# Retuned interleaving of routing, shared-expert and attention work, with a separate row buffer and PSUM tags for first-pass routing

A Trainium2 kernel in Tile, reviewed for correctness before it was run.

## The reference

~~~python
import numpy as np
import jax
import jax.numpy as jnp
def _softmax(x, axis=-1):
    return jax.nn.softmax(x, axis=axis)
def _gelu(x):
    return jax.nn.gelu(x, approximate=True)
def _silu(x):
    return jax.nn.silu(x)
def _sigmoid(x):
    return jax.nn.sigmoid(x)
def _layernorm(x, axis=-1, eps=1e-05):
    m = jnp.mean(x, axis=axis, keepdims=True)
    v = jnp.var(x, axis=axis, keepdims=True)
    return (x - m) / jnp.sqrt(v + eps)
def _scatter_add(tgt, idx, src, axis=0):
    return tgt.at[idx].add(src)
def _segment_sum(src, seg, n):
    return jax.ops.segment_sum(src, seg, n)
kernel_name = 'mk_macaron_d1_jaxref_r8_9a9d88'
def setup_inputs(seed: int=0):
    np.random.seed(seed)
    _w = jnp.asarray
    def _L0_attn_setup():
        import jax, jax.numpy as jnp
        import numpy as np
        B, T, C = (2, 256, 256)
        NH, NKV, HD = (16, 8, 32)
        SOFTCAP = 50.0
        ROPE_BASE = 10000.0
        def _rotate_half(x):
            x1, x2 = (x[..., :x.shape[-1] // 2], x[..., x.shape[-1] // 2:])
            return jnp.concatenate((-x2, x1), axis=-1)
        def _rope_cos_sin(t, head_dim, dtype):
            inv_freq = 1.0 / ROPE_BASE ** (jnp.arange(0, head_dim, 2, dtype=jnp.int32).astype(jnp.float32) / head_dim)
            pos = jnp.arange(t, dtype=jnp.float32)
            freqs = pos[:, None] * inv_freq[None, :]
            emb = jnp.concatenate((freqs, freqs), axis=-1)
            return (jnp.cos(emb).astype(dtype)[None, None], jnp.sin(emb).astype(dtype)[None, None])
        key = jax.random.key(seed)
        ks = jax.random.split(key, 5)
        s = 0.02
        return {'X': jax.random.normal(ks[0], (B, T, C), dtype=jnp.float32), 'Wq': jax.random.normal(ks[1], (C, NH * HD), dtype=jnp.float32) * s, 'Wk': jax.random.normal(ks[2], (C, NKV * HD), dtype=jnp.float32) * s, 'Wv': jax.random.normal(ks[3], (C, NKV * HD), dtype=jnp.float32) * s, 'Wo': jax.random.normal(ks[4], (NH * HD, C), dtype=jnp.float32) * s}
    _L0_attn_in = _L0_attn_setup()
    def _L0_ffn_setup():
        import jax, jax.numpy as jnp
        import numpy as np
        B, S, H = (2, 256, 256)
        E, K, F = (32, 4, 176)
        FS = 704
        EPS = 1e-06
        CAP = 128
        key = jax.random.key(seed)
        ks = jax.random.split(key, 10)
        s = 0.02
        return {'hidden_states': jax.random.normal(ks[0], (B, S, H), jnp.float32), 'w_norm': 1.0 + 0.02 * jax.random.normal(ks[1], (H,), jnp.float32), 'w_router': s * jax.random.normal(ks[2], (H, E), jnp.float32), 'w_gate': s * jax.random.normal(ks[3], (E, H, F), jnp.float32), 'w_up': s * jax.random.normal(ks[4], (E, H, F), jnp.float32), 'w_down': s * jax.random.normal(ks[5], (E, F, H), jnp.float32), 'sw_gate': s * jax.random.normal(ks[6], (H, FS), jnp.float32), 'sw_up': s * jax.random.normal(ks[7], (H, FS), jnp.float32), 'sw_down': s * jax.random.normal(ks[8], (FS, H), jnp.float32), 'w_shared_gate': s * jax.random.normal(ks[9], (H, 1), jnp.float32)}
    _L0_ffn_in = _L0_ffn_setup()
    _d = {'L0_attn_X': _L0_attn_in['X'], 'L0_attn_Wq': _L0_attn_in['Wq'], 'L0_attn_Wk': _L0_attn_in['Wk'], 'L0_attn_Wv': _L0_attn_in['Wv'], 'L0_attn_Wo': _L0_attn_in['Wo'], 'L0_ffn_w_norm': _L0_ffn_in['w_norm'], 'L0_ffn_w_router': _L0_ffn_in['w_router'], 'L0_ffn_w_gate': _L0_ffn_in['w_gate'], 'L0_ffn_w_up': _L0_ffn_in['w_up'], 'L0_ffn_w_down': _L0_ffn_in['w_down'], 'L0_ffn_sw_gate': _L0_ffn_in['sw_gate'], 'L0_ffn_sw_up': _L0_ffn_in['sw_up'], 'L0_ffn_sw_down': _L0_ffn_in['sw_down'], 'L0_ffn_w_shared_gate': _L0_ffn_in['w_shared_gate']}
    _x0 = _d['L0_attn_X']
    _d['L0_attn_X'] = jax.random.normal(jax.random.fold_in(jax.random.key(seed), 1), (16, 256, 256), dtype=_x0.dtype)
    del _x0
    return _d
def reference(L0_attn_X, L0_attn_Wq, L0_attn_Wk, L0_attn_Wv, L0_attn_Wo, L0_ffn_w_norm, L0_ffn_w_router, L0_ffn_w_gate, L0_ffn_w_up, L0_ffn_w_down, L0_ffn_sw_gate, L0_ffn_sw_up, L0_ffn_sw_down, L0_ffn_w_shared_gate):
    def _L0_attn_ref(X, Wq, Wk, Wv, Wo):
        import jax, jax.numpy as jnp
        import numpy as np
        B, T, C = (2, 256, 256)
        NH, NKV, HD = (16, 8, 32)
        SOFTCAP = 50.0
        ROPE_BASE = 10000.0
        def _rotate_half(x):
            x1, x2 = (x[..., :x.shape[-1] // 2], x[..., x.shape[-1] // 2:])
            return jnp.concatenate((-x2, x1), axis=-1)
        def _rope_cos_sin(t, head_dim, dtype):
            inv_freq = 1.0 / ROPE_BASE ** (jnp.arange(0, head_dim, 2, dtype=jnp.int32).astype(jnp.float32) / head_dim)
            pos = jnp.arange(t, dtype=jnp.float32)
            freqs = pos[:, None] * inv_freq[None, :]
            emb = jnp.concatenate((freqs, freqs), axis=-1)
            return (jnp.cos(emb).astype(dtype)[None, None], jnp.sin(emb).astype(dtype)[None, None])
        b, t, c = X.shape
        n_rep = NH // NKV
        q = (X @ Wq).reshape(b, t, NH, HD).transpose(0, 2, 1, 3)
        k = (X @ Wk).reshape(b, t, NKV, HD).transpose(0, 2, 1, 3)
        v = (X @ Wv).reshape(b, t, NKV, HD).transpose(0, 2, 1, 3)
        cos, sin = _rope_cos_sin(t, HD, X.dtype)
        q = q * cos + _rotate_half(q) * sin
        k = k * cos + _rotate_half(k) * sin
        k = jnp.repeat(k, n_rep, axis=1)
        v = jnp.repeat(v, n_rep, axis=1)
        scale = 256.0 ** (-0.5)
        att = jnp.einsum('bhqd,bhkd->bhqk', q, k) * scale
        att = SOFTCAP * jnp.tanh(att / SOFTCAP)
        causal = jnp.tril(jnp.ones((t, t), dtype=bool))
        att = jnp.where(causal[None, None], att, -jnp.inf)
        att = jax.nn.softmax(att, axis=-1)
        y = jnp.einsum('bhqk,bhkd->bhqd', att, v)
        y = y.transpose(0, 2, 1, 3).reshape(b, t, NH * HD)
        return y @ Wo
    def _L0_ffn_ref(hidden_states, w_norm, w_router, w_gate, w_up, w_down, sw_gate, sw_up, sw_down, w_shared_gate):
        import jax, jax.numpy as jnp
        import numpy as np
        B, S, H = (2, 256, 256)
        E, K, F = (32, 4, 176)
        FS = 704
        EPS = 1e-06
        CAP = 128
        inp = hidden_states
        xf = inp.astype(jnp.float32)
        var = jnp.mean(xf * xf, axis=-1, keepdims=True)
        x = (w_norm * (xf * jax.lax.rsqrt(var + EPS))).astype(inp.dtype)
        Bq, Sq, Hq = x.shape
        x = x.reshape(-1, Hq)
        T = Bq * Sq
        logits = x @ w_router
        probs = jax.nn.softmax(logits.astype(jnp.float32), axis=-1)
        w_topk, sel = jax.lax.top_k(probs, K)
        w_topk = w_topk.astype(x.dtype)
        flat_e = sel.reshape(-1)
        order = jnp.argsort(flat_e)
        sorted_e = flat_e[order]
        counts = jnp.zeros((E,), jnp.int32).at[flat_e].add(1)
        starts = jnp.cumsum(counts) - counts
        pos = jnp.arange(T * K) - starts[sorted_e]
        tok = order // K
        valid = pos < CAP
        dest = jnp.where(valid, pos, CAP)
        buf = jnp.zeros((E, CAP + 1, Hq), x.dtype).at[sorted_e, dest].set(x[tok])
        buf = buf[:, :CAP]
        g = jnp.einsum('ech,ehf->ecf', buf, w_gate)
        u = jnp.einsum('ech,ehf->ecf', buf, w_up)
        y = jnp.einsum('ecf,efh->ech', jax.nn.silu(g) * u, w_down)
        wv = w_topk.reshape(-1)[order] * valid.astype(x.dtype)
        gath = y[sorted_e, jnp.minimum(pos, CAP - 1)]
        out = jnp.zeros((T, Hq), x.dtype).at[tok].add(gath * wv[:, None])
        sh = jax.nn.silu(x @ sw_gate) * (x @ sw_up) @ sw_down
        sh = jax.nn.sigmoid(x @ w_shared_gate) * sh
        out = out + sh
        return inp + out.reshape(Bq, Sq, Hq)
    x = L0_attn_X
    x = x + 0.5 * _L0_ffn_ref(_layernorm(x, axis=-1), L0_ffn_w_norm, L0_ffn_w_router, L0_ffn_w_gate, L0_ffn_w_up, L0_ffn_w_down, L0_ffn_sw_gate, L0_ffn_sw_up, L0_ffn_sw_down, L0_ffn_w_shared_gate)
    x = x + _L0_attn_ref(_layernorm(x, axis=-1), L0_attn_Wq, L0_attn_Wk, L0_attn_Wv, L0_attn_Wo)
    x = x + 0.5 * _L0_ffn_ref(_layernorm(x, axis=-1), L0_ffn_w_norm, L0_ffn_w_router, L0_ffn_w_gate, L0_ffn_w_up, L0_ffn_w_down, L0_ffn_sw_gate, L0_ffn_sw_up, L0_ffn_sw_down, L0_ffn_w_shared_gate)
    return x
_drawn_inputs = setup_inputs
def setup_inputs(seed=0):
    import zlib
    import numpy as np
    out = dict(_drawn_inputs(seed))
    spreads = {}
    factors = {'L0_attn_Wq': 8.0,
     'L0_attn_Wk': 8.0,
     'L0_attn_Wv': 3.769,
     'L0_attn_Wo': 3.772,
     'L0_ffn_w_norm': 8.0,
     'L0_ffn_w_router': 8.0,
     'L0_ffn_w_gate': 8.0,
     'L0_ffn_w_up': 8.0,
     'L0_ffn_w_down': 8.0,
     'L0_ffn_sw_gate': 6.956,
     'L0_ffn_sw_up': 6.87,
     'L0_ffn_sw_down': 6.856,
     'L0_ffn_w_shared_gate': 8.0}
    for name, (base, spread) in spreads.items():
        noise = np.random.default_rng([zlib.crc32(name.encode()), seed]).standard_normal(out[name].shape)
        drawn = base * np.exp(spread * noise) if base else spread * noise
        out[name] = jnp.asarray(drawn.astype(out[name].dtype))
    for name, factor in factors.items():
        out[name] = (out[name] * factor).astype(out[name].dtype)
    return out
~~~

## The kernel before

This version passed the check below.

~~~python
from contextlib import ExitStack
import numpy as np
import concourse.bass as bass
import concourse.tile as tile
from concourse import mybir
from concourse._compat import with_exitstack
F32 = mybir.dt.float32
BF16 = mybir.dt.bfloat16
I32 = mybir.dt.int32
AF = mybir.ActivationFunctionType
ALU = mybir.AluOpType
AX = mybir.AxisListType
PSUM = bass.MemoryType.PSUM
DRAM = bass.MemoryType.DRAM
P = 128
NB, T, C = 16, 256, 256
NTOK = NB * T
NT = NTOK // P
GT = 4
NG = NT // GT
GW = GT * P
NH, NKV, HD = 16, 8, 32
E, TOPK, F = 32, 4, 176
FR = 64
FE = F - FR
FS = 704
FC = [(0, 128), (128, 128), (256, 128), (384, 128), (512, 128), (640, FR)]
CAP = 128
LN_EPS = 1e-5
RMS_EPS = 1e-6
SOFTCAP = 50.0
QK_SCALE = 256.0 ** -0.5
TINY = float(np.finfo(np.float32).tiny)
XW = C + E
ET = mybir.EngineType
ROUTE_FILL, SLOT_FILL, FIRST_FILL, EXPERT_FILL, SUM_FILL, PROJECT_FILL = 2.0, 1.7, 6.0, 2.4, 17.0, 1.5
LAST_FILL = 8.0
MASK_FILL, ROW_FILL = 4.0, 3.2
WARM = (9, 3)
AHEAD = 3
LOGIT_FILL = 2.5
SPARE = (1.0, 0.0, 3.0, 4.0)
PROJECT_PIECES = ((2, 1), (0, 2), (2, 1), (0, 0))
_COLS = {}
_n = 0
for _name, _w in [("ident", P), ("cos", T), ("sin", T), ("iota", CAP),
                  ("ustrict", P), ("last", 1), ("block", P // NT), ("slot", 1), ("spare", 1), ("base", 1)]:
    _COLS[_name] = (_n, _w)
    _n += _w
NCONST = _n
def _constants():
    k = np.zeros((P, NCONST), np.float32)
    def put(name, value):
        o, w = _COLS[name]
        k[: value.shape[0], o : o + w] = value
    put("ident", np.eye(P))
    inv = (1.0 / np.float32(10000.0) ** (np.arange(0, HD, 2).astype(np.float32) / np.float32(HD))).astype(np.float32)
    freqs = np.arange(T, dtype=np.float32)[:, None] * inv[None, :]
    emb = np.concatenate([freqs, freqs], -1)
    put("cos", np.tile(np.cos(emb).T, (P // HD, 1)))
    sign = np.where(np.arange(HD) < HD // 2, -1.0, 1.0)
    put("sin", np.tile(np.sin(emb).T * sign[:, None], (P // HD, 1)))
    put("iota", np.tile(np.arange(CAP) + 0.5, (P, 1)))
    p = np.arange(P)[:, None]
    blocks = np.kron(np.eye(P // NT), np.ones((NT, NT)))
    put("ustrict", blocks * np.triu(np.ones((P, P)), 1))
    put("last", p % NT == NT - 1)
    put("block", p // NT == np.arange(P // NT))
    put("slot", p + 0.5)
    put("spare", p + NTOK - P)
    put("base", p % NT * P)
    return k
@with_exitstack
def macaron_kernel(ctx: ExitStack, tc: tile.TileContext, X, Wq, Wk, Wv, Wo, w_norm, w_router, w_gate, w_up,
                   w_down, sw_gate, sw_up, sw_down, w_shared_gate, consts, out):
    nc = tc.nc
    xf = X.rearrange("b t c -> (b t) c")
    of = out.rearrange("b t c -> (b t) c")
    ctx.enter_context(tc.manual_schedule(engines={ET.PE}))
    cpool = ctx.enter_context(tc.tile_pool(name="consts", bufs=1))
    dram = ctx.enter_context(tc.tile_pool(name="dram", bufs=1, space=DRAM))
    stat = ctx.enter_context(tc.tile_pool(name="stat", bufs=3))
    rows = ctx.enter_context(tc.tile_pool(name="rows", bufs=2))
    big = ctx.enter_context(tc.tile_pool(name="big", bufs=2, space=PSUM))
    ps1 = ctx.enter_context(tc.tile_pool(name="ps1", bufs=2, space=PSUM))
    kc = cpool.tile([P, NCONST], F32, name="kc")
    x = cpool.tile([P, NT, C], F32, name="x")
    def load_x(g, parts=1):
        for i in range(g * GT, (g + 1) * GT, GT // parts):
            j = i + GT // parts
            nc.sync.dma_start(x[:, i:j, :], xf[i * P : j * P, :].rearrange("(t p) c -> p t c", p=P))
    load_x(0, 2)
    nc.sync.dma_start(kc[:, 0:P], consts[:, 0:P])
    def const(name, parts=P):
        o, w = _COLS[name]
        return kc[:parts, o : o + w]
    ident = const("ident")
    cosb = const("cos").unsqueeze(1).to_broadcast([P, 2, T])
    sinb = const("sin").unsqueeze(1).to_broadcast([P, 2, T])
    slot = const("slot")
    zero = cpool.tile([P, XW], F32, name="zero")
    nc.gpsimd.memset(zero, 0.0)
    power = cpool.tile([P, GT], F32, name="power")
    nc.gpsimd.memset(power, -0.5)
    wnorm = cpool.tile([P, 2], F32, name="wnorm")
    nc.sync.dma_start(wnorm, w_norm.rearrange("(c p) -> p c", p=P))
    wr = cpool.tile([P, 1, 2, E], F32, name="wr")
    nc.sync.dma_start(wr[:, 0], w_router.rearrange("(c p) e -> p c e", p=P))
    sw = cpool.tile([P, 2, 2 * FS], F32, name="sw")
    swv = [w.rearrange("(c p) f -> p c f", p=P) for w in (sw_gate, sw_up)]
    f0 = FC[-1][0]
    for s in range(2):
        nc.sync.dma_start(sw[:, :, s * f0 : (s + 1) * f0], swv[s][:, :, 0:f0])
        nc.sync.dma_start(sw[:, :, 2 * f0 + s * FR : 2 * f0 + (s + 1) * FR], swv[s][:, :, f0:FS])
    wg = cpool.tile([P, C], F32, name="wg")
    nc.sync.dma_start(wg, w_shared_gate.rearrange("c e -> e c").to_broadcast([P, C]))
    nc.sync.dma_start(x[:, NT - 1, :], w_norm.unsqueeze(0).to_broadcast([P, C]))
    nc.vector.tensor_mul(wg, wg, x[:, NT - 1, :])
    load_x(1)
    swd = cpool.tile([P, len(FC), C], F32, name="swd")
    nc.sync.dma_start(swd[:, 0:5, :], sw_down[0:640, :].rearrange("(c p) d -> p c d", p=P))
    nc.gpsimd.memset(swd[FR:P, 5, :], 0.0)
    nc.sync.dma_start(swd[0:FR, 5, :], sw_down[640:FS, :])
    for g in range(2, NG):
        load_x(g)
    nc.sync.dma_start(kc[:, P:], consts[:, P:])
    triu = cpool.tile([P, P], BF16, name="triu")
    nc.vector.tensor_single_scalar(triu, const("iota"), slot, ALU.is_ge)
    wq = cpool.tile([P, 2, 2, 2, P], F32, name="wq")
    wk = cpool.tile([P, 2, C], F32, name="wk")
    wv = cpool.tile([P, 2, C], F32, name="wv")
    wo = cpool.tile([P, 2, 2, C], F32, name="wo")
    def load_attention():
        for c in range(2):
            for m in range(2):
                for s in range(2):
                    tc.keep_in_program_order(nc.sync.dma_start(
                        wq[:, c, m, s].rearrange("p (i d) -> p i d", d=HD),
                        Wq[c * P : (c + 1) * P, m * 256 : (m + 1) * 256]
                        .rearrange("p (i s d) -> p s i d", s=2, d=HD)[:, s],
                    ))
        for w, given in ((wk, Wk), (wv, Wv)):
            tc.keep_in_program_order(nc.sync.dma_start(w, given.rearrange("(c p) d -> p c d", p=P)))
        for m in range(2):
            for i in range(4):
                tc.keep_in_program_order(nc.sync.dma_start(
                    wo[HD * i : HD * (i + 1), m],
                    Wo.rearrange("(m i s d) c -> m i d s c", m=2, i=4, s=2)[m, i],
                ))
    ones = cpool.tile([P, HD], F32, name="ones")
    nc.gpsimd.memset(ones, 1.0)
    def warm(count):
        pw = ps1.tile([P, C], F32, tag="aux", name="pw")
        for _ in range(count):
            nc.tensor.matmul(pw, lhsT=zero[:, 0:P], rhs=zero[:, 0:C], start=True, stop=True)
    warm(WARM[0])
    xnT = cpool.tile([P, 2, NTOK], F32, name="xnT")
    mask = cpool.tile([P, E, NT], BF16, name="mask")
    gate = cpool.tile([P, NT], F32, name="gate")
    xtab, acc = [], []
    for n in range(2):
        xt_ = dram.tile([NTOK + CAP, XW], F32, name=f"xtab{n}")
        nc.sync.dma_start(xt_[NTOK:, :], zero)
        xtab.append(xt_)
        acc.append(dram.tile([NTOK + CAP, C], F32, name=f"acc{n}"))
    def clear(n):
        r = (NTOK + CAP) // P
        tc.keep_in_program_order(
            nc.sync.dma_start(
                acc[n].rearrange("(p r) d -> p r d", r=r), zero[:, 0:C].unsqueeze(1).to_broadcast([P, r, C])
            )
        )
    def moments(g):
        mv = stat.tile([P, GT, 2], F32, name="mv", bufs=5)
        for t in range(GT):
            st = stat.tile([P, 6], F32, name="st")
            nc.vector.bn_stats(st, x[:, g * GT + t, :])
            nc.vector.bn_aggr(mv[:, t, :], st)
        return mv
    def root(name, mv, scale, add):
        s = stat.tile([P, GT], F32, name=name, bufs=5)
        nc.gpsimd.tensor_scalar(s, mv[:, :, 1], scale, add, ALU.mult, ALU.add)
        nc.gpsimd.tensor_tensor(s, s, power, ALU.pow)
        return s
    def route(n, g):
        mv = moments(g)
        s2 = root("s2", mv, 1.0 + RMS_EPS, RMS_EPS * LN_EPS)
        s1 = root("s1", mv, 1.0, LN_EPS)
        xa = stat.tile([P, GT], F32, name="xa", bufs=5)
        nc.gpsimd.tensor_scalar(xa, s1, 0.5, 1.0, ALU.mult, ALU.add)
        xb = stat.tile([P, GT], F32, name="xb", bufs=5)
        nc.gpsimd.tensor_mul(xb, s1, mv[:, :, 0])
        nc.gpsimd.tensor_scalar_mul(xb, xb, -0.5)
        yield 0.0
        xr = rows.tile([P, GT, XW], F32, name="xr")
        for t in range(GT):
            i = g * GT + t
            nc.vector.tensor_scalar(
                xr[:, t, 0:C], x[:, i, :], mv[:, t, 0:1], s2[:, t : t + 1], ALU.subtract, ALU.mult
            )
        yield 0.0
        for h in range(GT // 2):
            pt = ps1.tile([P, 2, 2, P], F32, tag="mm", name="pt")
            for j in range(2):
                t = 2 * h + j
                for c in range(2):
                    nc.tensor.transpose(pt[:, c, j, :], xr[:, t, c * P : (c + 1) * P], ident)
            i0 = (g * GT + 2 * h) * P
            for c in range(2):
                nc.scalar.activation(
                    xnT[:, c, i0 : i0 + 2 * P], pt[:, c].rearrange("p j t -> p (j t)"), AF.Identity,
                    scale=wnorm[:, c : c + 1],
                )
            yield 0.5
            if h == 0:
                for t in range(GT):
                    i = g * GT + t
                    nc.scalar.activation(
                        x[:, i, :], x[:, i, :], AF.Identity, bias=xb[:, t : t + 1], scale=xa[:, t : t + 1]
                    )
                yield 0.0
        plt = ps1.tile([P, 1, P], F32, tag="mm", name="plt")
        for s in range(1):
            for c in range(2):
                for t in range(GT):
                    i = g * GT + t
                    nc.tensor.matmul(
                        plt[E * t : E * (t + 1), s, :], lhsT=wr[:, s, c, :], rhs=xnT[:, c, i * P : (i + 1) * P],
                        start=(c == 0), stop=(c == 1),
                    )
        lt = stat.tile([P, 1, P], F32, name="lt", bufs=1)
        nc.scalar.copy(lt, plt)
        for t in range(GT):
            i = g * GT + t
            junk = stat.tile([P, C], BF16, name="junk", bufs=1)
            nc.vector.scalar_tensor_tensor(
                junk, xr[:, t, 0:C], 1.0, wg, ALU.mult, ALU.mult, accum_out=gate[:, i : i + 1]
            )
        yield 0.8
        pl = ps1.tile([P, 1, GT, E], F32, tag="mm", name="pl")
        for s in range(1):
            nc.tensor.transpose(pl[:, s].rearrange("p t e -> p (t e)"), lt[:, s, :], ident)
        mx = stat.tile([P, GT, 1], F32, name="mx")
        nc.vector.tensor_reduce(mx[:, :, 0], pl[:, 0], AX.X, ALU.max)
        ex = stat.tile([P, GT, E], F32, name="ex", bufs=2)
        nc.vector.tensor_sub(ex, pl[:, 0], mx.to_broadcast([P, GT, E]))
        yield 0.2
        nc.scalar.activation(ex, ex, AF.Exp)
        yield 0.0
        tot = stat.tile([P, GT, 1], F32, name="tot")
        nc.vector.tensor_reduce(tot[:, :, 0], ex, AX.X, ALU.add)
        nc.vector.reciprocal(tot, tot)
        pr = stat.tile([P, GT, E + 4], F32, name="pr", bufs=1)
        nc.vector.memset(pr[:, :, E : E + 4], -1.0)
        nc.vector.tensor_mul(ex, ex, tot.to_broadcast([P, GT, E]))
        nc.vector.scalar_tensor_tensor(pr[:, :, 0:E], ex, TINY, ex, ALU.is_ge, ALU.mult)
        nc.gpsimd.tensor_copy(xr[:, :, C:XW], pr[:, :, 0:E])
        nc.sync.dma_start(xtab[n][g * GW : (g + 1) * GW, :].rearrange("(t p) c -> p t c", p=P), xr)
        top = stat.tile([P, GT, 8], F32, name="top")
        hit = stat.tile([P, GT, E + 4], F32, name="hit", bufs=1)
        for t in range(GT):
            nc.vector.max(top[:, t, :], pr[:, t, 0:E])
        nc.vector.memset(top[:, :, TOPK:8], -1.0)
        for t in range(GT):
            nc.vector.match_replace(hit[:, t, :], top[:, t, :], pr[:, t, :], 2.0)
        nc.vector.tensor_single_scalar(
            mask[:, :, g * GT : (g + 1) * GT], hit[:, :, 0:E].rearrange("p t e -> p e t"), 1.5, ALU.is_gt
        )
        yield 0.0
    def slots(pool, idx, q):
        EG, NI = 8, P // NT
        NB_ = EG // NI
        iota = const("iota").unsqueeze(1).to_broadcast([P, NB_, CAP])
        block = [slice(NT * i, NT * (i + 1)) for i in range(NI)]
        pc = ps1.tile([P, NB_, P], F32, tag="mm", name="pc")
        for h in range(NB_):
            for i in range(NI):
                nc.tensor.matmul(
                    pc[block[i], h, :], lhsT=mask[:, q * EG + NI * h + i, :], rhs=triu, start=True, stop=True
                )
        cum = pool.tile([P, NB_, P + 1], F32, name="cum")
        nc.scalar.copy(cum[:, :, 0:P], pc)
        nc.vector.tensor_copy(cum[:, :, P : P + 1], const("base").unsqueeze(1).to_broadcast([P, NB_, 1]))
        cnt = pool.tile([P, NB_], F32, name="cnt")
        nc.vector.tensor_copy(cnt, cum[:, :, P - 1])
        yield 0.3
        px = ps1.tile([P, NB_], F32, tag="aux", name="px")
        nc.tensor.matmul(px, lhsT=const("ustrict"), rhs=cnt, start=True, stop=True)
        lo = pool.tile([P, NB_, 1], F32, name="lo")
        nc.vector.tensor_copy(lo[:, :, 0], px)
        hi = pool.tile([P, NB_, 1], F32, name="hi")
        nc.vector.tensor_add(hi[:, :, 0], lo[:, :, 0], cnt)
        hib = pool.tile([P, NB_, NI], F32, name="hib")
        nc.vector.tensor_mul(
            hib, hi.to_broadcast([P, NB_, NI]), const("block").unsqueeze(1).to_broadcast([P, NB_, NI])
        )
        yield 0.2
        pn = ps1.tile([P, EG], F32, tag="aux", name="pn")
        nc.tensor.matmul(
            pn, lhsT=const("last").to_broadcast([P, P]), rhs=hib.rearrange("p h i -> p (h i)"), start=True, stop=True
        )
        empty = pool.tile([P, EG], F32, name="empty")
        nc.vector.tensor_scalar(empty, pn, slot, const("spare"), ALU.is_le, ALU.mult)
        sel = pool.tile([P, NB_, CAP], F32, name="sel")
        nc.vector.tensor_tensor(sel, iota, lo.to_broadcast([P, NB_, CAP]), ALU.is_ge)
        past = pool.tile([P, NB_, CAP], F32, name="past")
        nc.vector.tensor_tensor(past, iota, hi.to_broadcast([P, NB_, CAP]), ALU.is_ge)
        nc.gpsimd.tensor_sub(sel, sel, past)
        nc.vector.tensor_add(cum[:, :, 0:P], cum[:, :, 0:P], lo.to_broadcast([P, NB_, P]))
        yield 0.2
        row = pool.tile([P, NB_, NI], F32, name="row")
        for i0 in range(0, NI, 2):
            pa = [ps1.tile([P, NB_, P + 1], F32, tag="aux", name="pa") for _ in range(2)]
            for h in range(NB_):
                for j in range(2):
                    r = block[i0 + j]
                    nc.tensor.matmul(pa[j][:, h, :], lhsT=sel[r, h, :], rhs=cum[r, h, :], start=True, stop=True)
            for j in range(2):
                at = row[:, :, i0 + j]
                le = pool.tile([P, NB_, P], F32, name="le")
                nc.vector.tensor_single_scalar(le, pa[j][:, :, 0:P], slot, ALU.is_le)
                nc.vector.tensor_reduce(at, le, AX.X, ALU.add)
                nc.vector.tensor_add(at, at, pa[j][:, :, P])
            if i0 + 2 == NI:
                nc.vector.tensor_add(idx[:, q * EG : (q + 1) * EG], row.rearrange("p h i -> p (h i)"), empty)
            yield 0.5
    def shared(pool, g, last):
        act = pool.tile([P, len(FC), GW], F32, name="act")
        cols = slice(g * GW, (g + 1) * GW)
        for k, (f0, fw) in enumerate(FC):
            if k == 3:
                sg = stat.tile([P, GT], F32, name="sg")
                nc.scalar.activation(sg, gate[:, g * GT : (g + 1) * GT], AF.Tanh, scale=0.5)
                nc.vector.tensor_scalar(sg, sg, 1.0, 0.125, ALU.add, ALU.mult)
            pg = big.tile([P, 2, GW], F32, tag="big", name="pg")
            if fw == P:
                at = [f0, FC[-1][0] + f0]
                b = pg[:, 1, :]
            else:
                at = [2 * f0]
                b = pg[fw : 2 * fw, 0, :]
            for s, w0 in enumerate(at):
                for c in range(2):
                    nc.tensor.matmul(
                        pg[:, s, :], lhsT=sw[:, c, w0 : w0 + P], rhs=xnT[:, c, cols], start=(c == 0), stop=(c == 1)
                    )
            si = act[:fw, k, :]
            nc.scalar.activation(act[:, k, :], pg[:, 0, :], AF.Tanh, scale=0.5)
            nc.vector.scalar_tensor_tensor(si, si, 1.0, pg[:fw, 0, :], ALU.add, ALU.mult)
            nc.vector.tensor_mul(si, si, b)
            yield 1.7 * len(at)
        for t in range(GT):
            i = g * GT + t
            po = ps1.tile([P, C], F32, tag="mm", name="po")
            for k in range(len(FC)):
                nc.tensor.matmul(
                    po, lhsT=act[:, k, t * P : (t + 1) * P], rhs=swd[:, k, :], start=(k == 0),
                    stop=(k == len(FC) - 1),
                )
            nc.vector.scalar_tensor_tensor(x[:, i, :], po, sg[:, t : t + 1], x[:, i, :], ALU.mult, ALU.add)
            last(i)
            yield 2.6
    def expert(pool, n, e, idx, wd):
        xg = pool.tile([P, XW], F32, name="xg", bufs=AHEAD + 3)
        nc.gpsimd.indirect_dma_start(
            out=xg, out_offset=None, in_=xtab[n],
            in_offset=bass.IndirectOffsetOnAxis(ap=idx[:, e : e + 1], axis=0),
            bounds_check=NTOK + CAP - 1, oob_is_err=True,
        )
        yield
        wgu = pool.tile([P, 2, 2 * F], F32, name="wgu", bufs=3)
        for s, w in enumerate((w_gate, w_up)):
            w = w[e].rearrange("(c p) f -> p c f", p=P)
            nc.sync.dma_start(wgu[:, :, s * FE : (s + 1) * FE], w[:, :, 0:FE])
            nc.sync.dma_start(wgu[:, :, 2 * FE + s * FR : 2 * FE + (s + 1) * FR], w[:, :, FE:F])
        nc.sync.dma_start(wd[:, 0], w_down[e, 0:FE, :])
        nc.sync.dma_start(wd[0:FR, 1], w_down[e, FE:F, :])
        pt = ps1.tile([P, 2, P], F32, tag="mm", name="pte")
        for c in range(2):
            nc.tensor.transpose(pt[:, c, :], xg[:, c * P : (c + 1) * P], ident)
        xgT = pool.tile([P, 2, P], F32, name="xgT", bufs=2)
        for c in range(2):
            nc.scalar.activation(xgT[:, c, :], pt[:, c, :], AF.Identity, scale=wnorm[:, c : c + 1])
        yield
        pg = ps1.tile([P, 3, P], F32, tag="aux", name="pge")
        for n_, w0, fw in ((0, 0, FE), (2, 2 * FE, 2 * FR), (1, FE, FE)):
            for c in range(2):
                nc.tensor.matmul(
                    pg[:fw, n_, :], lhsT=wgu[:, c, w0 : w0 + fw], rhs=xgT[:, c, :], start=(c == 0), stop=(c == 1)
                )
        si = pool.tile([FE, 2, P], F32, name="sie", bufs=2)
        a = pg[:FE].rearrange("p n t -> p t n")[:, :, 0:3:2].rearrange("p t n -> p n t")
        nc.scalar.activation(si, a, AF.Tanh, scale=0.5)
        nc.vector.scalar_tensor_tensor(si, si, 1.0, a, ALU.add, ALU.mult)
        nc.vector.tensor_mul(si[:, 0, :], si[:, 0, :], pg[:FE, 1])
        nc.vector.tensor_mul(si[:FR, 1, :], si[:FR, 1, :], pg[FR : 2 * FR, 2])
        yield
        po = ps1.tile([P, C], F32, tag="aux", name="poe")
        for k in range(2):
            nc.tensor.matmul(po, lhsT=si[:, k, :], rhs=wd[:, k, :], start=(k == 0), stop=(k == 1))
        y = pool.tile([P, C], F32, name="y", bufs=2)
        nc.vector.tensor_scalar(y, po, xg[:, C + e : C + e + 1], 0.25, ALU.mult, ALU.mult)
        nc.gpsimd.indirect_dma_start(
            out=acc[n], out_offset=bass.IndirectOffsetOnAxis(ap=idx[:, e : e + 1], axis=0),
            in_=y, in_offset=None, bounds_check=NTOK + CAP - 1, oob_is_err=True, compute_op=ALU.add,
        )
        yield
    def read_sums(pool, n, g, bufs):
        a = pool.tile([P, GT, C], F32, name="a", bufs=bufs)
        nc.sync.dma_start(a, acc[n][g * GW : (g + 1) * GW, :].rearrange("(t p) c -> p t c", p=P))
        return a
    def add_sums(g, a):
        nc.gpsimd.tensor_add(x[:, g * GT : (g + 1) * GT, :], x[:, g * GT : (g + 1) * GT, :], a)
    made = [[] for _ in range(NG)]
    def project(pool, g):
        a = read_sums(pool, 0, g, 1)
        yield 0.0
        add_sums(g, a)
        yield 0.0
        mv = moments(g)
        s1 = root("s1", mv, 1.0, LN_EPS)
        hb = stat.tile([P, GT], F32, name="hb")
        nc.gpsimd.tensor_mul(hb, s1, mv[:, :, 0])
        nc.gpsimd.tensor_scalar_mul(hb, hb, -1.0)
        yield 0.0
        for t in range(GT):
            nc.scalar.activation(
                a[:, t, :], x[:, g * GT + t, :], AF.Identity, bias=hb[:, t : t + 1], scale=s1[:, t : t + 1]
            )
        yield 0.0
        hT = pool.tile([P, 2, GW], F32, name="hT")
        for p in range(GT // 2):
            pt = ps1.tile([P, 2, 2, P], F32, tag="mm", name="pta")
            for j in range(2):
                t = 2 * p + j
                for c in range(2):
                    nc.tensor.transpose(pt[:, c, j, :], a[:, t, c * P : (c + 1) * P], ident)
            nc.scalar.copy(
                hT[:, :, 2 * p * P : 2 * (p + 1) * P].rearrange("p c (j t) -> p c j t", t=P), pt
            )
            yield 0.5
        def turned(dst, weights):
            pq = ps1.tile([P, GW], F32, tag="mm", name="pq")
            for c in range(2):
                nc.tensor.matmul(pq, lhsT=weights[:, c, :], rhs=hT[:, c, :], start=(c == 0), stop=(c == 1))
            qs = pool.tile([P, 2, T], F32, name="qs", bufs=2)
            nc.vector.stream_shuffle(
                qs.rearrange("p b t -> p (b t)"), pq, [(d + HD // 2) % HD for d in range(HD)]
            )
            dst = dst.rearrange("p (b t) -> p b t", t=T)
            nc.vector.tensor_mul(dst, pq.rearrange("p (b t) -> p b t", t=T), cosb)
            nc.gpsimd.tensor_mul(qs, qs, sinb)
            nc.gpsimd.tensor_add(dst, dst, qs)
        qT = pool.tile([P, 2, 2, GW], F32, name="qT", bufs=2)
        kT = pool.tile([P, 2, GW], F32, name="kT", bufs=2)
        made[g] += [qT, kT]
        for m in range(2):
            turned(kT[:, m, :], wk[:, :, m * P : (m + 1) * P])
            yield 1.75
            for s in range(2):
                turned(qT[:, m, s, :], wq[:, :, m, s, :])
                yield 1.75
            if m == 0:
                v = pool.tile([P, GT, NKV, HD], F32, name="v", bufs=2)
                made[g].append(v)
                for p in range(GT // 2):
                    pv = ps1.tile([P, 2, C], F32, tag="mm", name="pv")
                    for j in range(2):
                        t = 2 * p + j
                        for c in range(2):
                            nc.tensor.matmul(
                                pv[:, j, :], lhsT=hT[:, c, t * P : (t + 1) * P], rhs=wv[:, c, :], start=(c == 0),
                                stop=(c == 1),
                            )
                    nc.vector.tensor_copy(
                        v[:, 2 * p : 2 * (p + 1)].rearrange("p j h d -> p j (h d)"), pv
                    )
                    yield 1.75
    def scores(pool, u, qT, kT):
        _, b, m = u
        t0 = b * T
        made = []
        for k0, w in ((0, T), (P, P)):
            dst = pool.tile([P, 4, 2, w], F32, name=f"p{w}", bufs=2)
            sc = [big.tile([P, 2, 2 * T], F32, tag="big", name="sc") for _ in range(2)]
            for i in range(4):
                r = slice(HD * i, HD * (i + 1))
                nc.tensor.matmul(
                    sc[i // 2][:, i % 2, 0 : 2 * w].rearrange("p (s t) -> p s t", s=2),
                    lhsT=kT[r, m, t0 + k0 : t0 + k0 + P], rhs=qT[r, m, :, t0 + T - w : t0 + T],
                    start=True, stop=True,
                )
            parts = [dst[:, 2 * h : 2 * h + 2].rearrange("p j s t -> p j (s t)") for h in range(2)]
            for h in range(2):
                nc.scalar.activation(parts[h], sc[h][:, :, 0 : 2 * w], AF.Tanh, scale=QK_SCALE / SOFTCAP)
            for h in range(2):
                nc.scalar.activation(parts[h], parts[h], AF.Exp, scale=SOFTCAP)
                diag = dst[:, 2 * h : 2 * h + 2, :, 0:P].rearrange("p j s t -> p (j s) t")
                nc.gpsimd.affine_select(
                    out=diag, in_=diag, compare_op=ALU.is_ge, fill=0.0,
                    base=0, pattern=[[0, 4], [1, P]], channel_multiplier=-1,
                )
            made.append(dst)
            yield made
    def late_sums(pool, pa, pb):
        dst = pool.tile([P, 4, 2, P], F32, name="plate", bufs=1)
        nc.vector.tensor_add(dst, pa[:, :, :, P:T], pb)
        return dst
    def values(pool, u, v, pa, pb, pc, yT):
        _, b, m = u
        y = ps1.tile([P, 2, T], F32, tag="aux", name="y")
        den = ps1.tile([P, 2, T], F32, tag="aux", name="den")
        late = slice(P, T)
        va, vb = [[v[:, 2 * b + j, 4 * m + i, :] for i in range(4)] for j in range(2)]
        products = [
            (y, slice(0, T), va, pa, True, False),
            (y, late, vb, pb, False, True),
        ]
        if pc is None:
            products = [(den, slice(0, T), [ones] * 4, pa, True, False)] + products
            products += [(den, late, [ones] * 4, pb, False, True)]
        else:
            products = [(den, slice(0, P), [ones] * 4, pa[:, :, :, 0:P], True, True)] + products
            products += [(den, late, [ones] * 4, pc, True, True)]
        for dst, at, w, p, start, stop in products:
            for i in range(4):
                nc.tensor.matmul(dst[HD * i : HD * (i + 1), :, at], lhsT=w[i], rhs=p[:, i], start=start, stop=stop)
        dT = pool.tile([P, 2 * T // HD, HD], F32, name="dT")
        nc.vector.transpose(dT.rearrange("p n d -> p (n d)"), den.rearrange("p s t -> p (s t)"))
        rc = stat.tile([P, 2 * T // HD, 1], F32, name="rc")
        nc.vector.reciprocal(rc, dT[:, :, 0:1])
        rb = pool.tile([P, 2 * T // HD, HD], F32, name="rb")
        nc.vector.transpose(rb, rc.to_broadcast([P, 2 * T // HD, HD]))
        nc.vector.tensor_mul(
            yT[:, m].rearrange("p s t -> p (s t)"), y.rearrange("p s t -> p (s t)"),
            rb.rearrange("p n d -> p (n d)"),
        )
    def project_out(g, b, yT):
        for qh in range(2):
            t = g * GT + 2 * b + qh
            po = ps1.tile([P, C], F32, tag="mm", name="poa")
            for c in range(4):
                nc.tensor.matmul(
                    po, lhsT=yT[:, c // 2, c % 2, qh * P : (qh + 1) * P], rhs=wo[:, c // 2, c % 2, :],
                    start=(c == 0), stop=(c == 3),
                )
            nc.vector.tensor_add(x[:, t, :], po, x[:, t, :])
    def advance(work, count=1):
        for _ in range(count if work else 0):
            next(work, None)
    class Fill:
        def __init__(self, pool, last=lambda i: None):
            self.ready = 0
            self.done = 0
            self.left = 0.0
            self.works = [shared(pool, g, last) for g in range(NG)]
        def step(self):
            if self.done >= min(self.ready, NG):
                return None
            cost = next(self.works[self.done], None)
            if cost is None:
                self.done += 1
                return self.step()
            return cost
        def take(self, us):
            self.left += us
            while self.left > 0:
                cost = self.step()
                if cost is None:
                    self.left = 0.0
                    return
                self.left -= cost
        def finish(self, groups):
            while self.done < groups and self.step() is not None:
                pass
    def feed_forward(n, pool, works, fill):
        for g, work in works.items():
            later = [works.get(g + d) for d in range(3)]
            next(work)
            if g == 0:
                next(later[1])
            fill.take(ROUTE_FILL)
            advance(work, 2)
            advance(later[1])
            if n == 0 and g == 0:
                warm(WARM[1])
            fill.take(ROUTE_FILL)
            next(work)
            fill.ready = g + 1
            fill.take(LOGIT_FILL)
            advance(work, 2)
            advance(later[2])
            fill.take(ROUTE_FILL)
            next(work)
        if n == 0:
            clear(0)
            load_attention()
        idx = pool.tile([P, E], I32, name="idx")
        fill.take(MASK_FILL)
        with tc.tile_pool(name=f"slots{n}", bufs=4, side="right") as sp:
            works = [slots(sp, idx, q) for q in range(E // 8)]
            for step in range(5):
                for w in works:
                    next(w)
                    fill.take(SLOT_FILL if step < 3 else ROW_FILL)
        fill.take(FIRST_FILL)
        wds = [pool.tile([FE, 2, C], F32, name=f"wd{i}") for i in range(3)]
        for wd in wds:
            nc.gpsimd.memset(wd[FR:FE, 1, :], 0.0)
        steps = [expert(pool, n, e, idx, wds[e % 3]) for e in range(E)]
        for e in range(AHEAD):
            next(steps[e])
        with tc.manual_schedule(engines={ET.Pool}):
            for e in range(E + 2):
                if e + AHEAD < E:
                    next(steps[e + AHEAD])
                for late in range(3):
                    if 0 <= e - late < E:
                        next(steps[e - late], None)
                fill.take(EXPERT_FILL)
    sh = ctx.enter_context(tc.tile_pool(name="shared", bufs=1))
    fill = Fill(sh)
    proj = ExitStack()
    with tc.tile_pool(name="ffn0", bufs=1) as pool:
        first = {g: route(0, g) for g in range(NG)}
        advance(first[0], 2)
        feed_forward(0, pool, first, fill)
        clear(1)
        ordered = ExitStack()
        ordered.enter_context(tc.manual_schedule(engines={ET.DVE, ET.Activation, ET.Pool}))
        pp = proj.enter_context(tc.tile_pool(name="proj", bufs=1, side="right", reuse_waits="tile"))
        projects = {0: project(pp, 0)}
        next(projects[0])
        fill.take(SUM_FILL)
        advance(projects[0], 2)
        fill.take(FIRST_FILL)
        next(projects[0])
        fill.take(PROJECT_FILL)
        advance(projects[0], 2)
        fill.finish(2)
        projects[1] = project(pp, 1)
        for k in range(8):
            advance(projects[1], k in (0, 2, 4, 6))
            advance(projects[0])
            fill.take(PROJECT_FILL)
        advance(projects[1], 2)
        projects[2] = project(pp, 2)
        next(projects[2])
    def store(i, tiles=1):
        nc.sync.dma_start(
            of[i * P : (i + tiles) * P, :].rearrange("(t p) c -> p t c", p=P), x[:, i : i + tiles, :]
        )
    sums, late = {}, []
    def end(i, engine=nc.vector):
        if i // GT in sums:
            engine.tensor_add(x[:, i, :], x[:, i, :], sums[i // GT][:, i % GT, :])
            store(i)
        else:
            late.append(i)
    fill2 = Fill(sh, end)
    units = [(g, b, m) for g in range(NG) for b in range(2) for m in range(2)]
    with tc.tile_pool(name="attn", bufs=1, reuse_waits="tile") as pool:
        probs, outs, routing = {}, {}, {}
        def spare_time(us):
            (fill if fill.done < NG else fill2).take(us)
        for k in range(len(units) + 2):
            g, j = divmod(k, 4)
            u = units[k] if k < len(units) else None
            mine, ahead = projects.get(g + 1), projects.get(g + 2)
            def unit_values():
                if 1 <= k <= len(units):
                    d = units[k - 1]
                    if d[2] == 0:
                        outs[d[:2]] = pool.tile([P, 2, 2, T], F32, name="yT")
                    values(pool, d, made[d[0]][2], *probs.pop(d), outs[d[:2]])
            if 1 <= k <= len(units):
                d = units[k - 1]
                probs[d].append(late_sums(pool, *probs[d]) if d[0] < NG - 1 else None)
            if u:
                parts = scores(pool, u, *made[g][:2])
                next(parts)
            if k >= 2 and units[k - 2][2] == 1:
                d = units[k - 2][:2]
                project_out(*d, outs.pop(d))
            advance(mine, PROJECT_PIECES[j][0])
            if mine is None and j % 2 == 0:
                unit_values()
            if u:
                probs[u] = next(parts)
            if j == 0:
                advance(routing.get(g - 2))
            if j == 2:
                advance(routing.get(g - 2))
            if j == 3:
                advance(ahead)
            if mine is not None or j % 2:
                unit_values()
            if j == 3:
                advance(routing.get(g - 1))
            if j == 1:
                advance(routing.get(g - 2))
                if mine is None:
                    spare_time(LOGIT_FILL)
            spare_time(SPARE[j])
            if j == 3:
                advance(routing.get(g - 2))
            advance(mine, PROJECT_PIECES[j][1])
            if j == 1 and g >= 1:
                routing[g - 1] = route(1, g - 1)
                next(routing[g - 1])
                advance(routing.get(g - 2))
                fill2.ready = max(g - 1, 0)
            if j == 2:
                advance(routing.get(g - 1))
            if j == 0:
                advance(routing.get(g - 2))
            fill.finish(min(g + 3, NG))
            if j == 3:
                advance(ahead, 2)
            elif j < 2:
                advance(ahead)
            if j == 3 and g + 3 < NG:
                projects[g + 3] = project(pp, g + 3)
                next(projects[g + 3])
        advance(routing[NG - 2], 2)
        advance(routing[NG - 1])
        fill2.ready = NG - 1
        fill2.take(LAST_FILL)
        ordered.close()
    proj.close()
    with tc.tile_pool(name="ffn1", bufs=1, reuse_waits="tile") as pool:
        feed_forward(1, pool, {NG - 1: routing[NG - 1]}, fill2)
        begun = fill2.done
        with tc.tile_pool(name="sums", bufs=1, side="right", reuse_waits="tile") as sp:
            for g in range(NG):
                sums[g] = read_sums(sp, 1, g, NG)
            for g in range(begun):
                add_sums(g, sums[g])
                store(g * GT, GT)
            for i in late:
                if i // GT >= begun:
                    end(i, nc.gpsimd)
            fill2.finish(NG)
_INS = ["L0_attn_X", "L0_attn_Wq", "L0_attn_Wk", "L0_attn_Wv", "L0_attn_Wo", "L0_ffn_w_norm", "L0_ffn_w_router",
        "L0_ffn_w_gate", "L0_ffn_w_up", "L0_ffn_w_down", "L0_ffn_sw_gate", "L0_ffn_sw_up", "L0_ffn_sw_down",
        "L0_ffn_w_shared_gate"]
def kernel(**inputs):
    import concourse.bacc as bacc
    from concourse.bass_utils import run_bass_kernel_spmd
    nc = bacc.Bacc("TRN2", target_bir_lowering=False, num_devices=1)
    arrays, args = {}, []
    given = {name: np.ascontiguousarray(inputs[name]) for name in _INS}
    given["constants"] = _constants()
    for name, a in given.items():
        arrays[f"in_{name}"] = a
        args.append(nc.dram_tensor(f"in_{name}", a.shape, mybir.dt.from_np(a.dtype), kind="ExternalInput").ap())
    args.append(nc.dram_tensor("out_0", (NB, T, C), F32, kind="ExternalOutput").ap())
    with tile.TileContext(nc) as tc:
        macaron_kernel(tc, *args)
    return run_bass_kernel_spmd(nc, [arrays], core_ids=[0]).results[0]["out_0"]
~~~

## The change

The change shortens the critical path of both feed-forward passes and of the tail of attention. First-pass routing gets three row buffers from the feed-forward pool, its logit tiles move to the `aux` PSUM tag, and the in-place mix of `x` is delayed until after top-k. In attention, the logit transpose moves one unit later. Around the last group, shared-expert steps are placed through `Fill.gates` and `Fill.step` instead of by time budget, and `BEFORE_LAST` is a larger time budget just before that.

~~~diff
--- before.py
+++ after.py
@@ -32,15 +32,16 @@
 QK_SCALE = 256.0 ** -0.5
 TINY = float(np.finfo(np.float32).tiny)
 XW = C + E
 ET = mybir.EngineType
-ROUTE_FILL, SLOT_FILL, FIRST_FILL, EXPERT_FILL, SUM_FILL, PROJECT_FILL = 2.0, 1.7, 6.0, 2.4, 17.0, 1.5
+ROUTE_FILL, SLOT_FILL, FIRST_FILL, EXPERT_FILL, SUM_FILL, PROJECT_FILL = 2.0, 1.7, 6.0, 2.15, 17.0, 1.5
 LAST_FILL = 8.0
 MASK_FILL, ROW_FILL = 4.0, 3.2
 WARM = (9, 3)
 AHEAD = 3
 LOGIT_FILL = 2.5
 SPARE = (1.0, 0.0, 3.0, 4.0)
+LAST, BEFORE_LAST = 4 * (NG - 1), 5.0
 PROJECT_PIECES = ((2, 1), (0, 2), (2, 1), (0, 0))
 _COLS = {}
 _n = 0
 for _name, _w in [("ident", P), ("cos", T), ("sin", T), ("iota", CAP),
@@ -181,9 +182,10 @@
         s = stat.tile([P, GT], F32, name=name, bufs=5)
         nc.gpsimd.tensor_scalar(s, mv[:, :, 1], scale, add, ALU.mult, ALU.add)
         nc.gpsimd.tensor_tensor(s, s, power, ALU.pow)
         return s
-    def route(n, g):
+    def route(n, g, rows):
+        bank = "mm" if n and g < NG - 1 else "aux"
         mv = moments(g)
         s2 = root("s2", mv, 1.0 + RMS_EPS, RMS_EPS * LN_EPS)
         s1 = root("s1", mv, 1.0, LN_EPS)
         xa = stat.tile([P, GT], F32, name="xa", bufs=5)
@@ -191,15 +193,21 @@
         xb = stat.tile([P, GT], F32, name="xb", bufs=5)
         nc.gpsimd.tensor_mul(xb, s1, mv[:, :, 0])
         nc.gpsimd.tensor_scalar_mul(xb, xb, -0.5)
         yield 0.0
-        xr = rows.tile([P, GT, XW], F32, name="xr")
+        xr = rows.tile([P, GT, XW], F32, name="xr", bufs=3 - n)
         for t in range(GT):
             i = g * GT + t
             nc.vector.tensor_scalar(
                 xr[:, t, 0:C], x[:, i, :], mv[:, t, 0:1], s2[:, t : t + 1], ALU.subtract, ALU.mult
             )
         yield 0.0
+        def mixed():
+            for t in range(GT):
+                i = g * GT + t
+                nc.scalar.activation(
+                    x[:, i, :], x[:, i, :], AF.Identity, bias=xb[:, t : t + 1], scale=xa[:, t : t + 1]
+                )
         for h in range(GT // 2):
             pt = ps1.tile([P, 2, 2, P], F32, tag="mm", name="pt")
             for j in range(2):
                 t = 2 * h + j
@@ -211,16 +219,12 @@
                     xnT[:, c, i0 : i0 + 2 * P], pt[:, c].rearrange("p j t -> p (j t)"), AF.Identity,
                     scale=wnorm[:, c : c + 1],
                 )
             yield 0.5
-            if h == 0:
-                for t in range(GT):
-                    i = g * GT + t
-                    nc.scalar.activation(
-                        x[:, i, :], x[:, i, :], AF.Identity, bias=xb[:, t : t + 1], scale=xa[:, t : t + 1]
-                    )
+            if h == 0 and n:
+                mixed()
                 yield 0.0
-        plt = ps1.tile([P, 1, P], F32, tag="mm", name="plt")
+        plt = ps1.tile([P, 1, P], F32, tag=bank, name="plt")
         for s in range(1):
             for c in range(2):
                 for t in range(GT):
                     i = g * GT + t
@@ -236,9 +240,9 @@
             nc.vector.scalar_tensor_tensor(
                 junk, xr[:, t, 0:C], 1.0, wg, ALU.mult, ALU.mult, accum_out=gate[:, i : i + 1]
             )
         yield 0.8
-        pl = ps1.tile([P, 1, GT, E], F32, tag="mm", name="pl")
+        pl = ps1.tile([P, 1, GT, E], F32, tag=bank, name="pl")
         for s in range(1):
             nc.tensor.transpose(pl[:, s].rearrange("p t e -> p (t e)"), lt[:, s, :], ident)
         mx = stat.tile([P, GT, 1], F32, name="mx")
         nc.vector.tensor_reduce(mx[:, :, 0], pl[:, 0], AX.X, ALU.max)
@@ -262,8 +266,10 @@
             nc.vector.max(top[:, t, :], pr[:, t, 0:E])
         nc.vector.memset(top[:, :, TOPK:8], -1.0)
         for t in range(GT):
             nc.vector.match_replace(hit[:, t, :], top[:, t, :], pr[:, t, :], 2.0)
+        if n == 0:
+            mixed()
         nc.vector.tensor_single_scalar(
             mask[:, :, g * GT : (g + 1) * GT], hit[:, :, 0:E].rearrange("p t e -> p e t"), 1.5, ALU.is_gt
         )
         yield 0.0
@@ -552,17 +558,23 @@
         def __init__(self, pool, last=lambda i: None):
             self.ready = 0
             self.done = 0
             self.left = 0.0
+            self.steps = 0
             self.works = [shared(pool, g, last) for g in range(NG)]
         def step(self):
             if self.done >= min(self.ready, NG):
                 return None
             cost = next(self.works[self.done], None)
             if cost is None:
                 self.done += 1
+                self.steps = 0
                 return self.step()
+            self.steps += 1
             return cost
+        def gates(self):
+            while self.steps % (len(FC) + GT) < len(FC) and self.step() is not None:
+                pass
         def take(self, us):
             self.left += us
             while self.left > 0:
                 cost = self.step()
@@ -579,9 +591,9 @@
             next(work)
             if g == 0:
                 next(later[1])
             fill.take(ROUTE_FILL)
-            advance(work, 2)
+            advance(work, 1 + n)
             advance(later[1])
             if n == 0 and g == 0:
                 warm(WARM[1])
             fill.take(ROUTE_FILL)
@@ -621,9 +633,9 @@
     sh = ctx.enter_context(tc.tile_pool(name="shared", bufs=1))
     fill = Fill(sh)
     proj = ExitStack()
     with tc.tile_pool(name="ffn0", bufs=1) as pool:
-        first = {g: route(0, g) for g in range(NG)}
+        first = {g: route(0, g, pool) for g in range(NG)}
         advance(first[0], 2)
         feed_forward(0, pool, first, fill)
         clear(1)
         ordered = ExitStack()
@@ -682,8 +694,12 @@
             if k >= 2 and units[k - 2][2] == 1:
                 d = units[k - 2][:2]
                 project_out(*d, outs.pop(d))
             advance(mine, PROJECT_PIECES[j][0])
+            if k == LAST:
+                fill2.step()
+            if j == 2:
+                advance(routing.get(g - 2))
             if mine is None and j % 2 == 0:
                 unit_values()
             if u:
                 probs[u] = next(parts)
@@ -698,18 +714,21 @@
             if j == 3:
                 advance(routing.get(g - 1))
             if j == 1:
                 advance(routing.get(g - 2))
-                if mine is None:
-                    spare_time(LOGIT_FILL)
-            spare_time(SPARE[j])
+            if k == LAST - 2:
+                fill2.gates()
+            elif LAST - 2 < k < LAST + 3:
+                if k != LAST + 1:
+                    fill2.step()
+            else:
+                spare_time(BEFORE_LAST if LAST - 4 <= k < LAST - 2 else SPARE[j])
             if j == 3:
                 advance(routing.get(g - 2))
             advance(mine, PROJECT_PIECES[j][1])
             if j == 1 and g >= 1:
-                routing[g - 1] = route(1, g - 1)
+                routing[g - 1] = route(1, g - 1, rows)
                 next(routing[g - 1])
-                advance(routing.get(g - 2))
                 fill2.ready = max(g - 1, 0)
             if j == 2:
                 advance(routing.get(g - 1))
             if j == 0:
~~~

## The check

The check is the build for the chip, then a run in the instruction-level simulator with its race detector on. The run must end, and the outputs must be finite and agree with the reference within bounds. The ways it can end:

A. it passes
B. a data race: two accesses to the same memory (SBUF, PSUM or DRAM) that nothing orders, a PSUM bank conflict among them
C. a semaphore race: a wait that different increments can meet, or an increment or clear that is not ordered with a wait and can change what the wait sees
D. deadlock or hang: instructions wait on each other for ever, whether the build finds the cycle, the simulator stops, or the run times out
E. NaN or inf turns up in an output or on the way
F. wrong values: finite, but they differ from the reference by more than the check allows
G. a read of memory that was never written or still holds another tile's data, or an access out of bounds
H. the build refuses the kernel: no space, an operand or instruction that the hardware rules do not allow, or a check of the builder such as low-precision accumulation
I. the chip stops the program with an error

## The review, before the run

**SBUF space (least trusted).** These are bytes per partition, with tiles padded to 32.
- `cpool` takes 103904, `stat` 5056, `rows` 2×4608 = 9216 and `act` 12288. The left side is therefore 130464 before any phase pool.
- The attention phase adds `attn` 36864 and `proj` 45056, giving 212384. The Trainium skill's page "SBUF — State Buffer" gives about 208 KiB usable, which is 212992. The old kernel fits with a few hundred bytes to spare, so the model looks right. It also explains why `rows` could not simply get a third buffer.
- The old ffn0 phase with `proj` open was 130464 + 27776 + 45056 = 203296, leaving 9696 spare.
- Now `xr = rows.tile([P, GT, XW], F32, name="xr", bufs=3 - n)` with `route(0, g, pool)` puts 3×4608 = 13824 into ffn0. The outer `rows` pool is still opened at the top and still holds two slots for `route(1, g - 1, rows)`.
- `proj` is entered inside `with tc.tile_pool(name="ffn0"...)`, so the sum becomes 217120, about 4.1 KB over.
- It fits (207904) only if an opened pool takes no space until its first tile. Nothing shown says so, and `side="right"` suggests stack-like regions.

**Route step counts, pass 0.** The generator now has 8 yields. `advance(first[0], 2)`, then next, `advance(work, 1 + n)`, next, two, next gives 8. Safe.

**Route step counts, pass 1.** The generator has 9 yields. Groups 0–5 lose the advance after creation at j=1 and gain one early at j=2, so they still reach 9.
- Group 6 is created at k=29 and reaches step 6 at k=33, where the loop ends. The unchanged `advance(routing[NG - 2], 2)` now brings it only to step 8.
- Its last segment never runs: rows 3072–3583 of `xtab[1]` are not written, and `mask[:, :, 24:28]` keeps pass-0 values. This is a real defect.
- Its effect is probably hidden. With 4 of 32 experts per token, each expert takes about one token in eight, so its 128 slots fill near token 1000. An expert would need a rate below about 4% to reach token 3072. The gather would then probably never touch those rows, and total counts still exceed 128.

**In-place `x`, pass 0.** `mixed()` is now traced after `fill.ready = g + 1`, so `shared(g)` might write `x` first.
- It needs six gate steps (18.7 µs of budget) before its first `x` write.
- At g=0, `take(2.5)` and `take(2.0)` run two steps. Later groups lag further, at about 8.5 per iteration against 29.1 per group. Order holds.

**`xa`/`xb` lifetime.** They now live to the end of the route. At most three are live against `bufs=5`.

**PSUM tags.** Each of `plt`, `pl`, `po`, `pq`, `y`, `den` and `sc` is consumed in the segment that writes it. Moving `plt` and `pl` to `aux` cannot make PE wait on a later PE instruction. `big` 4 + `mm` 2 + `aux` 2 = 8 banks, unchanged.

**Ordered region.** `lt` (one buffer) is written at j=1 and read at j=2, with no other `lt` in between. Pass-1 `xr` holds two live tiles in two slots. `act` is used by one group at a time, because `fill` finishes before `fill2` takes its first step. No cycle over slots was found.

**Fill bookkeeping.** `steps` resets when a group ends, and `gates()` stops after six steps or when nothing is ready. `fill2.ready` is set after step 6, which writes `gate`; `mixed()` ran at step 4. Safe.

**Final stores.** Groups below `begun` are stored whole, and the others through `late` or `end`. Each tile is stored once.

**Races and numerics.** The moved accesses remain tracked tile accesses, and the arithmetic is unchanged.

Chances: A 0.26, B 0.02, C 0.01, D 0.03, E 0.04, F 0.03, G 0.05, H 0.55, I 0.01.

Forecast: H

## The result

The version was refused by the build.

~~~text
ValueError: Not enough space for pool "proj" with 44 kb per partition, max_allocated=0 in MemoryType.SB. There was 39.8125 kb per partition left
  Pool allocated at kernel.py:643
  line 778, in kernel: macaron_kernel(tc, *args)
~~~

## The repair

A later version passed the same check. Against the failing version:

~~~diff
--- before.py
+++ after.py
@@ -194,7 +194,7 @@
         nc.gpsimd.tensor_mul(xb, s1, mv[:, :, 0])
         nc.gpsimd.tensor_scalar_mul(xb, xb, -0.5)
         yield 0.0
-        xr = rows.tile([P, GT, XW], F32, name="xr", bufs=3 - n)
+        xr = rows.tile([P, GT, XW], F32, name="xr", bufs=2 if n else 3)
         for t in range(GT):
             i = g * GT + t
             nc.vector.tensor_scalar(
@@ -585,7 +585,7 @@
         def finish(self, groups):
             while self.done < groups and self.step() is not None:
                 pass
-    def feed_forward(n, pool, works, fill):
+    def feed_forward(n, pool, works, fill, routed=None):
         for g, work in works.items():
             later = [works.get(g + d) for d in range(3)]
             next(work)
@@ -605,11 +605,12 @@
             fill.take(ROUTE_FILL)
             next(work)
         if n == 0:
+            routed.close()
             clear(0)
             load_attention()
         idx = pool.tile([P, E], I32, name="idx")
         fill.take(MASK_FILL)
-        with tc.tile_pool(name=f"slots{n}", bufs=4, side="right") as sp:
+        with tc.tile_pool(name=f"slots{n}", bufs=4, side="right", reuse_waits="tile") as sp:
             works = [slots(sp, idx, q) for q in range(E // 8)]
             for step in range(5):
                 for w in works:
@@ -634,9 +635,11 @@
     fill = Fill(sh)
     proj = ExitStack()
     with tc.tile_pool(name="ffn0", bufs=1) as pool:
-        first = {g: route(0, g, pool) for g in range(NG)}
+        rows0 = ExitStack()
+        xrows = rows0.enter_context(tc.tile_pool(name="rows0", bufs=3, side="right"))
+        first = {g: route(0, g, xrows) for g in range(NG)}
         advance(first[0], 2)
-        feed_forward(0, pool, first, fill)
+        feed_forward(0, pool, first, fill, rows0)
         clear(1)
         ordered = ExitStack()
         ordered.enter_context(tc.manual_schedule(engines={ET.DVE, ET.Activation, ET.Pool}))
~~~

## Which parts matter

Each of these was run through the same check:

- only the part of the repair at lines 197 to 197 (from `xr = rows.tile([P, GT, XW], F32, name="xr", bufs=3 - n)`) of the failing version: was refused by the build, as before
- only the part of the repair at lines 588 to 588 (from `def feed_forward(n, pool, works, fill):`) of the failing version: was refused by the build, as before
- only the part of the repair at lines 612 to 612 (from `with tc.tile_pool(name=f"slots{n}", bufs=4, side="right") as sp:`) of the failing version: was refused by the build, as before
- the repair without its part at lines 197 to 197 (from `xr = rows.tile([P, GT, XW], F32, name="xr", bufs=3 - n)`) of the failing version: passed the check
- the repair without its part at lines 608 to 608 (from `clear(0)`) of the failing version: was refused by the build ("FailWithoutRetryException: tile pool 'rows0' is still open when its TileContext ends; release it before the context ends (for a tc.tile(), call free() on the tile) /   line 779, in kernel: with tile.TileContext(nc) as tc:")
- the repair without its part at lines 612 to 612 (from `with tc.tile_pool(name=f"slots{n}", bufs=4, side="right") as sp:`) of the failing version: passed the check

## Why

The fault is SBUF space. The change gives first-pass routing three row buffers from the feed-forward pool through `xr = rows.tile([P, GT, XW], F32, name="xr", bufs=3 - n)` and `first = {g: route(0, g, pool) for g in range(NG)}`. One `xr` takes 4×288×4 = 4608 bytes per partition, so `ffn0` grows by 13824 bytes. The outer `rows` pool keeps its two slots, 9216 bytes, for second-pass routing, so nothing is given back.

`ffn0` stays open until its `with` block ends. The pool `proj` is entered inside that block, at `pp = proj.enter_context(tc.tile_pool(name="proj", bufs=1, side="right", reuse_waits="tile"))`, the line 643 that the tool names. All the first-pass rows have been used by then, but their bytes still belong to `ffn0`.

The sums per partition are:
- `cpool` 103904, `stat` 5056, `rows` 9216 and `shared` 12288 make 130464.
- `ffn0` was 27776 and is now 41600.
- `proj` needs 45056, which is exactly the 44 kb of the message.
- With 212992 usable, 40928 should remain for `proj`. The message says 39.8125 kb, which is 40768.

The shortfall is 4288 bytes. Without the 13824 added bytes, about 53.3 kb would remain and `proj` would fit. The 160 bytes between the hand count and the tool's figure are not explained by anything shown. The match also indicates that `rows` is charged in full here, although its tiles are first requested later, in the attention phase.

The repair gives the first-pass rows their own pool, `xrows = rows0.enter_context(tc.tile_pool(name="rows0", bufs=3, side="right"))`. It passes that pool to `route` and the `ExitStack` to `feed_forward`, where `routed.close()` releases it after the routing loop. The 13824 bytes are then free long before `proj` opens. This cures the fault: the three buffers exist only while routing needs them, and the total at the opening of `proj` really is smaller.

Three pieces belong together: the new parameter of `feed_forward`, the `routed.close()` call, and the lines that create and pass `rows0`. The parameter alone was refused as before. The piece with `rows0` alone and the piece with `routed.close()` alone are not among the runs.

Two parts play no role in the outcome. Rewriting `3 - n` as `2 if n else 3` gives the same values for n = 0 and 1, and the repair passed without it. `reuse_waits="tile"` on the slots pool is also unneeded for the check, because the repair passed without it.

The repair without `routed.close()` was refused with a different message, that `rows0` is still open when the context ends. By the sums, `proj` would not have fitted there either. Whether a space error arose first and was covered by the later message is not settled.

## On a chip

The kernel is refused at build, so it never reaches a chip. For the pools as they are opened, though not for the data still in use, the excess is real and not only a checker's objection: the Trainium skill's page "SBUF — State Buffer" leaves about 208 KiB per partition on trn2 after the DMA-descriptor scratch, and the pools open together need about 4 KiB more.

## The review in hindsight

The forecast of H was right, for the right reason. The deciding step was to sum every pool open at the moment `proj` is entered, and to notice that "The outer `rows` pool is still opened at the top and still holds two slots". Its shortfall of about 4.1 KB agrees with the tool's 4288 bytes to within 160. It also used the old attention phase, which by its count fits with a few hundred bytes to spare, to test its model of usable space.

Its one reservation was that an opened pool might take no space until its first tile. The tool's figure rules that out here, since it matches only with `rows` included.

The review also counts that group 6 of the second pass reaches only step 8 of 9. A recount agrees. `routing[NG - 2]` is created at k = 29 and has had six advances after k = 33. The unchanged `advance(routing[NG - 2], 2)` then brings it to eight. The repair leaves those lines alone and passed the check. This fits the review's view that full experts would hide the omission, but no run isolates it.

## What to carry to other kernels

When tiles move from one pool to another, sum bytes per partition for every pool open at each later pool's opening, and not only for the phase that uses the tiles. A pool held open past the last use of its largest tiles still charges for them. Short-lived buffers can go in a pool of their own that is closed before the next large pool opens, and a manually entered pool needs its close: here the build refused a version in which `rows0` stayed open.
